# A change to a kernel

A Trainium2 kernel in raw Bass. Each change is traced through the code before it is run; then its result is given, and at the end why.

## The inputs

From the reference program:

~~~python
kernel_name = 'mk_flamingo_gated_d2_seqx_r8_1b7cf7'
~~~

The reference program's inputs, by name, type and shape:

~~~text
x: float32 [16, 128, 256]
ctx_2048: float32 [16, 128, 256]
mask_SxS2_bc0: bool [128, 128]
mask_BxS2_bk0: bool [16, 128]
g_xattn: float32 [2]
g_ffn: float32 [2]
L0_xattn_Wq: float32 [256, 256]
L0_xattn_bq: float32 [256]
L0_xattn_Wk: float32 [64, 256]
L0_xattn_bk: float32 [64]
L0_xattn_Wv: float32 [64, 256]
L0_xattn_bv: float32 [64]
L0_xattn_Wo: float32 [256, 256]
L0_xattn_bo: float32 [256]
L0_ffn_w_up: float32 [512, 256]
L0_ffn_w_down: float32 [256, 512]
L1_xattn_ln_w: float32 [256]
L1_xattn_ln_b: float32 [256]
L1_xattn_wq: float32 [2048, 256]
L1_xattn_wq_scale: float32 []
L1_xattn_q_in_scale: float32 [256]
L1_xattn_wqx: float32 [2048, 256]
L1_xattn_wqx_scale: float32 []
L1_xattn_qx_in_scale: float32 [256]
L1_xattn_wk: float32 [1024, 256]
L1_xattn_wk_scale: float32 []
L1_xattn_k_in_scale: float32 [256]
L1_xattn_wv: float32 [1024, 256]
L1_xattn_wv_scale: float32 []
L1_xattn_v_in_scale: float32 [256]
L1_xattn_w_kv_x: float32 [2048, 256]
L1_xattn_qln_w: float32 [128]
L1_xattn_qln_b: float32 [128]
L1_xattn_kln_w: float32 [128]
L1_xattn_kln_b: float32 [128]
L1_xattn_qxln_w: float32 [128]
L1_xattn_qxln_b: float32 [128]
L1_xattn_kxln_w: float32 [128]
L1_xattn_kxln_b: float32 [128]
L1_xattn_wproj: float32 [256, 4096]
L1_xattn_proj_w_scale: float32 []
L1_xattn_proj_in_scale: float32 []
L1_xattn_proj_smooth: float32 [4096]
L1_ffn_Wr: float32 [8, 256]
L1_ffn_Win: float32 [8, 512, 256]
L1_ffn_Wout: float32 [8, 256, 512]
~~~

## The kernel

This version passes the check below. Parts that the changes do not touch are left out, as marked.

~~~python
from contextlib import ExitStack
import numpy as np
import concourse.bass as bass
from concourse import mybir
from concourse.alu_op_type import AluOpType as ALU
ACT = mybir.ActivationFunctionType
AX = mybir.AxisListType.X
F32 = mybir.dt.float32
F16 = mybir.dt.float16
BF16 = mybir.dt.bfloat16
U16 = mybir.dt.uint16
U8 = mybir.dt.uint8
U32 = mybir.dt.uint32
I32 = mybir.dt.int32
P = 128
B = 16
D = 256
KD = D // P
# ... lines 19 to 22 left out
SLOT = 2 * D + 4
# ... lines 24 to 27 left out
        self.sem, self.per, self.lead = nc.alloc_semaphore(name), per, lead
    def prime(self, engine):
        engine.sem_inc(self.sem, self.per * self.lead)
    def at(self, i, k=None):
        return (i + self.lead) * self.per + (self.per if k is None else k)
class Chain:
    def __init__(self, nc, name, per):
        self.sem, self.per, self.name = nc.alloc_semaphore(name), per, name
    def start(self, engine, i):
        self.engine, self.i, self.n = engine, i, 0
    def link(self, instruction):
        instruction.then_inc(self.sem, 1)
        self.n += 1
        self.engine.wait_ge(self.sem, self.i * self.per + self.n)
    def end(self):
        assert self.n == self.per, f"chain {self.name}: {self.n} links"
class Pieces:
    def __init__(self, nc):
        self.nc, self.flags, self.pieces = nc, {}, {}
    def flag(self, name, owner, per=1, lead=1):
# ... lines 48 to 50 left out
    def piece(self, name, engine):
        def keep(f):
            self.pieces[(name, engine)] = f
            return f
        return keep
    def run(self, block, before, body, after, loop):
        for owner, hook in (("tensor", block.tensor), ("vector", block.vector), ("scalar", block.scalar),
                            ("gpsimd", block.gpsimd), ("sync", block.sync)):
            self.program(owner, hook, before, body, after, loop)
    def run_pipelined(self, block, orders, count, ahead, behind):
        def at(owner, i):
            return [(name, i + shift, *item) for name, shift, *item in orders(owner)]
# ... lines 63 to 87 left out
        name, _, item = word.partition(":")
# ... lines 89 to 94 left out
def prepare_common(nc, a):
# ... lines 96 to 106 left out
    t["blank"] = nc.alloc_sbuf_tensor("blank_slot", [P, SLOT], F16)
    t["slots"] = nc.dram_tensor("slots", [SLOTS, SLOT], F16, kind="Internal").ap()
    t["picked"] = nc.dram_tensor("picked", [2 * B * P, D], F32, kind="Internal").ap()
    number = nc.alloc_sbuf_tensor("token_number", [P, B], I32)
    loaded, made, cast, gated = (nc.alloc_semaphore(n) for n in ("common_loaded", "ident_made", "common_cast", "gates_made"))
    with nc.Block() as block:
        @block.sync
        def _(e):
            for q in range(4):
                e.dma_start(t["x"][:, 4 * q:4 * q + 4, :],
                            a["x"][4 * q:4 * q + 4].rearrange("b p d -> p b d")).then_inc(loaded, 16)
        @block.gpsimd
        def _(e):
# ... lines 120 to 130 left out
            e.iota(number[:, :], pattern=[[P, B]], base=0, channel_multiplier=1).then_inc(made, 1)
            e.memset(t["blank"][:, 0:2 * D], 0.0)
            e.memset(t["blank"][:, :].bitcast(F32)[:, D:D + 1], NOWHERE)
            e.memset(t["blank"][:, :].bitcast(F32)[:, D + 1:D + 2], 0.0).then_inc(made, 1)
# ... lines 135 to 138 left out
        def _(e):
            for n, g in enumerate((a["g_xattn"], a["g_ffn"])):
                e.dma_start(t["gates"][:, 2 * n:2 * n + 2],
                            g.unsqueeze(0).to_broadcast([P, 2])).then_inc(loaded, 16)
# ... lines 143 to 168 left out
def layer0(nc, a, t, ctx):
# ... lines 170 to 188 left out
    psum = [ctx.enter_context(nc.psum_tensor(f"ps0_{n}", [P, 512], F32)) for n in range(8)]
# ... lines 190 to 195 left out
    with nc.Block() as block:
        @block.sync
        def _(e):
            e.dma_start(bq[:, :], a["bq"]).then_inc(early, 16)
            e.dma_start(bo[:, :], a["bo"].unsqueeze(0).to_broadcast([P, D])).then_inc(early, 16)
            e.dma_start(wq[:, :, :], a["WqT"].rearrange("(k p) n -> p k n", p=P)).then_inc(early, 16)
            e.dma_start(causal8[:, :], a["causal"]).then_inc(early, 16)
            e.dma_start(pad8[:, :, :], a["padding"].unsqueeze(0).to_broadcast([P, B, P])).then_inc(early, 16)
# ... lines 204 to 207 left out
            e.dma_start(bv[:, :], a["bv"].unsqueeze(0).to_broadcast([P, G0 * HD0])).then_inc(wdone, 16)
# ... lines 209 to 234 left out
    def _(e, i):
        e.wait_ge(summed, 1)
        e.matmul(F1[:, 0:2], t["ones"][:, :], steps[:, 0, :], start=True, stop=True).then_inc(summed, 1)
    @s.piece("made", "tensor")
    def _(e, i):
        e.wait_ge(summed, 3)
        e.wait_ge(late, 16 * 7)
    @s.piece("late", "vector")
    def _(e, i):
        chain = Chain(nc, "w0_chain", 10)
# ... lines 245 to 263 left out
    S = psum[1:5]
    O = psum[5]
    stats = sb("stats_p", [P, 6])
    mv = sb("mv_p", [P, 2])
    spare = sb("spare", [P, 1])
    rstd = sb("rstd_p", [P, 1])
# ... lines 270 to 299 left out
    sig = s.flag
# ... lines 301 to 323 left out
    def _(e, i):
        c_p1.start(e, i)
        c_p1.link(e.bn_stats(stats[:, :], x[:, i, :]))
        e.memset(spare[:, :], 0.0)
        e.bn_aggr(mv[:, :], stats[:, :]).then_inc(p_stat.sem, 1)
        c_p1.end()
    c_p1g = Chain(nc, "c_p1g", 1)
    @s.piece("P1", "gpsimd")
    def _(e, i):
        c_p1g.start(e, i)
        e.wait_ge(p_stat.sem, p_stat.at(i))
        c_p1g.link(e.tensor_tensor(rstd[:, :], mv[:, 1:2], t["eps"][:, 0:1], ALU.add))
        e.tensor_tensor(rstd[:, :], rstd[:, :], t["half"][:, 0:1], ALU.pow).then_inc(p_rstd.sem, 1)
        e.wait_ge(pe_v.sem, pe_v.at(i - 1))
        e.tensor_copy(cT[:, :, :], ctxT[:, :, bass.ds(i * P, P)]).then_inc(p_ctx.sem, 1)
        c_p1g.end()
    @s.piece("XB", "gpsimd")
    def _(e, i):
        e.wait_ge(p_xn.sem, p_xn.at(i))
        e.tensor_tensor(x[:, i, :], x[:, i, :], gbo[:, :], ALU.add).then_inc(g_bias.sem, 1)
    @s.piece("P2", "vector")
    def _(e, i):
        e.wait_ge(p_rstd.sem, p_rstd.at(i))
        e.tensor_scalar(xn[:, :], x[:, i, :], mv[:, 0:1], rstd[:, 0:1], ALU.subtract, ALU.mult).then_inc(p_xn.sem, 1)
    @s.piece("P2", "tensor")
    def _(e, i):
        e.wait_ge(p_xn.sem, p_xn.at(i))
        e.wait_ge(p_v32.sem, p_v32.at(i - 1))
        for k in range(KD):
            last = e.transpose(xt_ps[:, k * P:(k + 1) * P], xn[:, k * P:(k + 1) * P], ident[:, :])
        last.then_inc(pe_xT.sem, 1)
    @s.piece("P2", "scalar")
    def _(e, i):
        e.wait_ge(pe_xT.sem, pe_xT.at(i))
        e.activation(xnT[:, :, :].rearrange("p k t -> p (k t)"), xt_ps[:, 0:D], ACT.Copy).then_inc(p_xT.sem, 1)
# ... lines 359 to 378 left out
    def _(e, i):
        e.wait_ge(a_part.sem, a_part.at(i))
        for hi, bias, n in ((Q_HI, bq, 0), (K_HI, bk, 2)):
            for m in range(KD):
                last = e.scalar_tensor_tensor(qk_part[:, hi + 1, m, :], xt_ps[:, (n + m) * P:(n + m + 1) * P],
                                              bias[:, m:m + 1], qk_part[:, hi, m, :], ALU.add, ALU.subtract)
# ... lines 385 to 388 left out
    def _(e, i):
        e.wait_ge(p_part.sem, p_part.at(i))
        for n, (q, k) in enumerate(((Q_HI, K_HI), (Q_LO, K_HI), (Q_HI, K_LO))):
            for j in range(4):
                e.dma_start(qk_in[n * GP:(n + 1) * GP, :, j * KD:(j + 1) * KD, :],
                            qk_part[j * GP:(j + 1) * GP, q:k + 1:k - q, :, :]).then_inc(d_stack.sem, 16)
# ... lines 395 to 404 left out
    def _(e, i):
        e.wait_ge(d_stack.sem, d_stack.at(i))
        e.wait_ge(pe_S.sem, pe_S.at(i - 1))
        for r in range(R0 // 2, R0):
            last = e.activation(kb[:, :, r, :], qk_in[:, 1, :, :], ACT.Copy, scale=pick[0:GS, r:r + 1])
        last.then_inc(a_in.sem, 1)
    @s.piece("P4", "tensor")
    def _(e, i):
        e.wait_ge(p_part.sem, p_part.at(i))
        for k in range(KD):
            last = e.matmul(xt_ps[:, 0:G0 * HD0], cT[:, k, :], wv[:, k, :], start=(k == 0), stop=(k == KD - 1))
        last.then_inc(pe_v.sem, 1)
    @s.piece("P4v", "vector")
    def _(e, i):
        e.wait_ge(pe_v.sem, pe_v.at(i))
        e.tensor_tensor(v32[:, :, 0, :], xt_ps[:, 0:G0 * HD0].rearrange("p (g d) -> p g d", g=G0),
                        bv[:, :].rearrange("p (g d) -> p g d", g=G0), ALU.add).then_inc(p_v32.sem, 1)
    c_v = Chain(nc, "c_v0", 1)
    @s.piece("P4w", "vector")
    def _(e, i):
# ... lines 425 to 427 left out
        twice = v32[:, :, :, :].to_broadcast([P, G0, 2, HD0])
        c_v.link(e.tensor_copy(vp[:, 0, :, :, 0, :], twice))
        e.tensor_copy(vp[:, 1, :, :, 0, :], vp[:, 0, :, :, 0, :])
        e.tensor_tensor(vp[:, 0, :, :, 1, :], twice, vp[:, 0, :, :, 0, :], ALU.subtract).then_inc(p_v.sem, 1)
        c_v.end()
    @s.piece("S", "tensor")
# ... lines 434 to 442 left out
    def _(e, i, g):
        e.wait_ge(pe_S.sem, pe_S.at(i, g + 1))
        e.tensor_reduce(nmax[:, g, :], S[g % 4][:, :].rearrange("p (r t) -> p r t", r=R0), AX, ALU.max,
                        negate=True).then_inc(v_max.sem, 1)
    @s.piece("S", "scalar")
    def _(e, i, g):
        e.wait_ge(v_max.sem, v_max.at(i, g + 1))
        for r in range(R0):
            last = e.activation(prob[:, g % 4, r, :], S[g % 4][:, r * P:(r + 1) * P], ACT.Exp,
                                bias=nmax[:, g, r:r + 1], accum_out=rowsum[:, g, r:r + 1])
        last.then_inc(a_exp.sem, 1)
    @s.piece("R", "vector")
    def _(e, i, g):
        e.wait_ge(a_exp.sem, a_exp.at(i, g + 1))
        e.reciprocal(rinv[:, g, :], rowsum[:, g, :]).then_inc(v_inv.sem, 1)
    @s.piece("R", "gpsimd")
    def _(e, i, g):
        e.wait_ge(v_inv.sem, v_inv.at(i, g + 1))
        e.tensor_tensor(prob[:, g % 4, :, :], prob[:, g % 4, :, :], spread(rinv[:, g, :], P),
                        ALU.mult).then_inc(g_norm.sem, 1)
    @s.piece("T", "tensor")
    def _(e, i, g):
        e.wait_ge(g_norm.sem, g_norm.at(i, g + 1))
        for r in range(R0):
            last = e.transpose(S[g % 4][:, r * P:(r + 1) * P], prob[:, g % 4, r, :], ident[:, :])
        last.then_inc(pe_T.sem, 1)
    @s.piece("T", "scalar")
    def _(e, i, g):
        e.wait_ge(pe_T.sem, pe_T.at(i, g + 1))
        e.activation(probT[:, 0, g % 4, :], S[g % 4][:, :], ACT.Copy).then_inc(a_PT.sem, 1)
    @s.piece("T", "vector")
    def _(e, i, g):
        e.wait_ge(a_PT.sem, a_PT.at(i, g + 1))
        e.tensor_tensor(probT[:, 1, g % 4, :], S[g % 4][:, :], probT[:, 0, g % 4, :], ALU.subtract).then_inc(v_PT.sem, 1)
    @s.piece("V", "tensor")
    def _(e, i, g):
# ... lines 479 to 485 left out
        for part in range(2):
            m = e.matmul(O[GP * j:GP * j + GP, :], vp[:, part, g, :, :, :].rearrange("p a b d -> p (a b d)"),
                         probT[:, part, g % 4, :], start=(part == 0), stop=(part == 1), tile_position=(0, GP * j))
# ... lines 489 to 491 left out
    def _(e, i, g):
        if g % 4 == 3:
            e.wait_ge(pe_O.sem, pe_O.at(i, g // 4 + 1))
            n = g // 4
            e.wait_ge(v_oT.sem, v_oT.at(i - 1) if n == 0 else v_oT.at(i, 1))
            e.activation(o_hi[:, :], O[:, :], ACT.Copy).then_inc(a_oh.sem, 1)
    @s.piece("Vs", "vector")
    def _(e, i, g):
        if g % 4 == 3:
# ... lines 501 to 503 left out
            e.scalar_tensor_tensor(oT[:, n, :, :].rearrange("p r t -> p (r t)"), o_hi[:, :], low_row[:, 0:1],
                                   O[:, :], ALU.mult, ALU.add).then_inc(v_oT.sem, 1)
    @s.piece("W", "tensor")
    def _(e, i):
        e.wait_ge(v_oT.sem, v_oT.at(i))
        e.wait_ge(a_hT.sem, a_hT.at(i - 1))
        for half in range(2):
            for r in range(R0):
                for part in range(2):
                    last = e.matmul(F0[:, 0:D], oT[:, half, r, :], wo[:, part, half, r, :],
                                    start=(half == r == part == 0), stop=(half == 1 and r == R0 - 1 and part == 1))
        last.then_inc(pe_W.sem, 1)
    @s.piece("Wv", "vector")
    def _(e, i):
        e.wait_ge(pe_W.sem, pe_W.at(i))
        e.wait_ge(g_bias.sem, g_bias.at(i))
        e.scalar_tensor_tensor(x[:, i, :], F0[:, 0:D], out_gate[:, 0:1], x[:, i, :], ALU.mult, ALU.add).then_inc(v_x1.sem, 1)
    c_f1 = Chain(nc, "c_f1", 1)
    @s.piece("F1", "vector")
    def _(e, i):
# ... lines 524 to 529 left out
        c_f1.end()
    c_f1g = Chain(nc, "c_f1g", 1)
    @s.piece("F1", "gpsimd")
    def _(e, i):
        c_f1g.start(e, i)
        e.wait_ge(f_stat.sem, f_stat.at(i))
        c_f1g.link(e.tensor_tensor(rstd_f[:, :], mv_f[:, 1:2], t["eps"][:, 0:1], ALU.add))
        e.tensor_tensor(rstd_f[:, :], rstd_f[:, :], t["half"][:, 0:1], ALU.pow).then_inc(f_rstd.sem, 1)
        c_f1g.end()
    @s.piece("F2", "vector")
    def _(e, i):
        e.wait_ge(f_rstd.sem, f_rstd.at(i))
        e.tensor_scalar(yn[:, :], x[:, i, :], mv_f[:, 0:1], rstd_f[:, 0:1], ALU.subtract,
                        ALU.mult).then_inc(f_yn.sem, 1)
    @s.piece("F2", "tensor")
    def _(e, i):
        e.wait_ge(f_yn.sem, f_yn.at(i))
        for k in range(KD):
            last = e.transpose(F0[:, k * P:(k + 1) * P], yn[:, k * P:(k + 1) * P], ident[:, :])
        last.then_inc(pe_yT.sem, 1)
    @s.piece("F2", "scalar")
    def _(e, i):
        e.wait_ge(pe_yT.sem, pe_yT.at(i))
        e.activation(ynT[:, :, :].rearrange("p k t -> p (k t)"), F0[:, 0:D], ACT.Copy).then_inc(a_yT.sem, 1)
    @s.piece("F3", "tensor")
    def _(e, i):
        e.wait_ge(a_yT.sem, a_yT.at(i))
        e.wait_ge(v_x2.sem, v_x2.at(i - 1))
        for k in range(KD):
            last = e.matmul(F1[:, 0:D], ynT[:, k, :], had1[:, k, :], start=(k == 0), stop=(k == KD - 1))
        last.then_inc(pe_h1.sem, 1)
    def quantise(e, chain, src, width, norm, c, rnd, out, done):
# ... lines 562 to 574 left out
        e.tensor_scalar(out, rnd, MAGIC, None, ALU.subtract).then_inc(done.sem, 1)
    c_f3 = Chain(nc, "c_f3", 5)
    @s.piece("F3q", "vector")
    def _(e, i):
        c_f3.start(e, i)
        e.wait_ge(pe_h1.sem, pe_h1.at(i))
        quantise(e, c_f3, F1[:, 0:D], D, D**-0.5, 0, rnd1[:, :], q1[:, :], v_q1)
        c_f3.end()
    @s.piece("F4", "tensor")
    def _(e, i):
        e.wait_ge(v_q1.sem, v_q1.at(i))
        for k in range(KD):
            last = e.transpose(F0[:, k * 64:(k + 1) * 64].bitcast(BF16), q1[:, k * P:(k + 1) * P], ident_b[:, :])
        last.then_inc(pe_q1.sem, 1)
    @s.piece("F4u", "tensor")
    def _(e, i):
        e.wait_ge(a_q1.sem, a_q1.at(i))
        for k in range(KD):
            last = e.matmul(F1[:, :], q1T[:, k, :], wup[:, k, :], start=(k == 0), stop=(k == KD - 1))
        last.then_inc(pe_up.sem, 1)
    c_f4 = Chain(nc, "c_f4", 1)
    @s.piece("F4", "scalar")
    def _(e, i):
        e.wait_ge(pe_q1.sem, pe_q1.at(i))
        e.activation(q1T[:, :, :].rearrange("p k t -> p (k t)"), F0[:, 0:P].bitcast(BF16), ACT.Copy).then_inc(a_q1.sem, 1)
    @s.piece("F4u", "scalar")
    def _(e, i):
        c_f4.start(e, i)
        e.wait_ge(pe_up.sem, pe_up.at(i))
        c_f4.link(e.activation(up[:, :], F1[:, :], ACT.Relu))
        e.activation(hid[:, :, :].rearrange("p k n -> p (k n)"), up[:, :], ACT.Square).then_inc(a_hid.sem, 1)
        c_f4.end()
    c_f4v = Chain(nc, "c_f4v", 2)
    @s.piece("F4", "vector")
    def _(e, i):
        c_f4v.start(e, i)
        c_f4v.link(e.tensor_scalar(quant[:, 3:4], quant[:, 0:1], w_scale[:, 0:1], 1.0 / 127.0, ALU.mult, ALU.mult))
        c_f4v.link(e.tensor_tensor(quant[:, 7:8], quant[:, 3:4], quant[:, 3:4], ALU.mult))
        c_f4v.end()
    c_f5 = Chain(nc, "c_f5", 1)
    @s.piece("F5v", "gpsimd")
    def _(e, i):
# ... lines 617 to 620 left out
        c_f5.link(e.tensor_tensor(fly[:, 1:4:2, :], hid[:, 0:4:2, :], hid[:, 1:4:2, :], ALU.subtract))
        e.tensor_tensor(hid[:, 0:2, :], fly[:, 0:2, :], fly[:, 2:4, :], ALU.add)
        e.tensor_tensor(hid[:, 2:4, :], fly[:, 0:2, :], fly[:, 2:4, :], ALU.subtract).then_inc(g_fly.sem, 1)
        c_f5.end()
    @s.piece("F5", "tensor")
    def _(e, i):
        e.wait_ge(g_fly.sem, g_fly.at(i))
        for k in range(KF):
            last = e.transpose(F0[:, k * P:(k + 1) * P], hid[:, k, :], ident[:, :])
        last.then_inc(pe_hT.sem, 1)
    @s.piece("F5", "scalar")
    def _(e, i):
        e.wait_ge(pe_hT.sem, pe_hT.at(i))
        e.wait_ge(pe_h2.sem, pe_h2.at(i - 1))
        e.activation(hidT[:, :, :].rearrange("p k t -> p (k t)"), F0[:, :], ACT.Copy).then_inc(a_hT.sem, 1)
    @s.piece("F6", "tensor")
    def _(e, i):
        e.wait_ge(a_hT.sem, a_hT.at(i))
        for k in range(KF):
            last = e.matmul(F1[:, k * P:(k + 1) * P], hidT[:, k, :], had2[:, :], start=True, stop=True)
        last.then_inc(pe_h2.sem, 1)
    c_f6 = Chain(nc, "c_f6", 6)
    @s.piece("F6q", "vector")
    def _(e, i):
        c_f6.start(e, i)
        e.wait_ge(pe_h2.sem, pe_h2.at(i))
        quantise(e, c_f6, F1[:, :], FF, FF**-0.5, 4, rnd2[:, :], q2[:, :], v_q2)
        c_f6.end()
    @s.piece("F7", "tensor")
    def _(e, i):
        e.wait_ge(v_q2.sem, v_q2.at(i))
        for k in range(KF):
            last = e.transpose(F1[:, k * 64:(k + 1) * 64].bitcast(BF16), q2[:, k * P:(k + 1) * P], ident_b[:, :])
        last.then_inc(pe_q2.sem, 1)
    @s.piece("F7d", "tensor")
    def _(e, i):
        e.wait_ge(a_q2.sem, a_q2.at(i))
        for k in range(KF):
            last = e.matmul(F1[:, 0:D], q2T[:, k, :], wdn[:, k, :], start=(k == 0), stop=(k == KF - 1))
        last.then_inc(pe_dn.sem, 1)
    @s.piece("F7", "scalar")
    def _(e, i):
        e.wait_ge(pe_q2.sem, pe_q2.at(i))
        e.activation(q2T[:, :, :].rearrange("p k t -> p (k t)"), F1[:, 0:2 * P].bitcast(BF16),
                     ACT.Copy).then_inc(a_q2.sem, 1)
    c_f7 = Chain(nc, "c_f7", 2)
    @s.piece("F7v", "vector")
    def _(e, i):
# ... lines 669 to 674 left out
        c_f7.end()
    def body(owner, i):
        return [(name, i + shift, *item) for name, shift, *item in order(ORDER0[owner])]
    def some(owner, i):
        return [step for step in body(owner, i) if 0 <= step[1] < B]
    def before(owner):
        return [(n, 0) for n in ("P1", "P2", "XB", "P3", "P3h", "P3v", "P3s", "P4", "P4v", "late", "P3k")] + [
            ("S", 0, 0), ("S", 0, 1), ("R", 0, 0)] + some(owner, 0) + [("made", 0)] + some(owner, 1)
    def after(owner):
        return some(owner, B - 1) + some(owner, B) + some(owner, B + 1)
    with nc.Block() as block:
        s.run(block, before, body, after, (2, B - 1))
G1, HD1 = 8, 128
J = 4
# ... lines 689 to 691 left out
F8_MAX = 448.0
F8_TINY = 2.0**-6
F8_SHIFT = 1.5 * 2.0**4
EXPONENT = 0x7F80
FILLS = 36
class Parting:
# ... lines 698 to 713 left out
            e.dma_start(self.like(n, src), src).then_inc(self.got[n % self.ring], 16)
    def wait_load(self, e, n):
        e.wait_ge(self.got[n % self.ring], 16 * (n // self.ring + 1))
    def wait_high(self, e, n):
        e.wait_ge(self.high, n + 1)
    def wait_low(self, e, n):
        e.wait_ge(self.low, n + 1)
    def high_part(self, scalar, n):
        part, factor = self.items[n][2][0], self.items[n][3]
        scalar.activation(part, self.like(n, part), ACT.Copy, scale=factor).then_inc(self.high, 1)
    def low_part(self, vector, n):
# ... lines 725 to 734 stand in the diff
def rounds(text, b, known):
    steps = []
    for j in range(J):
        for word in text.split():
            word, _, only = word.partition("@")
            if only and int(only.rstrip("+-")) != j:
                continue
            shift = only.count("+") - only.count("-") if only else word.count("+") - word.count("-")
            name, _, item = word.rstrip("+-").partition(":")
            items = (int(item),) if item else ()
            if only:
                if not known or 0 <= b + shift < B:
                    steps.append((name, b + shift, J * b + j) + items)
            elif not known or 0 <= J * b + j + shift < J * B:
                steps.append((name, J * b + j + shift, b + (j + shift) // J, (j + shift) % J) + items)
    return steps
def layer1_attention(nc, a, t, ctx):
# ... lines 752 to 755 left out
    wb = sb("w_proj_in", [P, KD, 2, J * W1], F16)
    wp = sb("w_proj_out", [P, 2, 32, D], F16)
    cx = sb("ctx_parts", [P, KD, 2, B * P], F16)
# ... lines 759 to 776 left out
    for name, k, c0, w, sc, centred in items:
        parts = [wb[:, k, hl, :].rearrange("p (j c) -> p j c", j=J)[:, :, c0:c0 + w] for hl in range(2)]
        work_items.append((a[name].rearrange("(k p) n -> p k n", p=P)[:, k, :], J * w, parts,
# ... lines 780 to 786 left out
    with nc.sbuf_tensor("raw1", [P, NRAW, 2048], F32) as raw, nc.sbuf_tensor("head_sum", [P, NRAW, 16], F32) as head_sum:
# ... lines 788 to 797 left out
        with nc.Block() as block:
            @block.sync
            def _(e):
# ... lines 801 to 803 left out
                e.dma_start(wsc[:, :], a["w_scales"].unsqueeze(0).to_broadcast([P, 5])).then_inc(small, 16)
                e.dma_start(psc[:, :], a["proj_in_scale"].unsqueeze(0).to_broadcast([P, 1])).then_inc(small, 16)
# ... lines 806 to 808 left out
            @block.scalar
# ... lines 810 to 815 left out
            @block.gpsimd
            def _(e):
                e.sem_clear(t["spent"])
                for n, (_, width, _, _, centred) in enumerate(work_items):
                    if centred:
# ... lines 821 to 823 left out
                        e.tensor_tensor(byhead, byhead, spread(head_sum[:, n % NRAW, 0:heads], HD1),
                                        ALU.subtract).then_inc(centred_, 1)
                e.wait_ge(centred_, centred_before(len(work_items)))
            @block.vector
            def _(e):
                chain = Chain(nc, "w1_chain", 15 + centred_before(len(work_items)))
# ... lines 830 to 854 left out
                    e.tensor_scalar(m, m, 1.0 / HD1, None, ALU.mult).then_inc(meant, 1)
                ahead = 2
                for n in range(-ahead, len(work_items)):
                    if n + ahead < len(work_items) and work_items[n + ahead][4]:
                        mean(n + ahead)
                    if n >= 0:
                        parting.wait_high(e, n)
                        parting.low_part(e, n)
                chain.end()
                parting.wait_low(e, len(work_items) - 1)
    xq = sb("xq", [P, KD, 4, 2 * P], BF16)
# ... lines 866 to 875 stand in the diff
    hn = sb("heads_n", [P, 3, 4, HD1])
    hT = sb("headsT", [P, 3, 4, P])
    v = sb("v1", [P, 2, 2, HD1])
    nmax, rowsum, rinv = sb("nmax1", [P, 2, 4]), sb("rowsum1", [P, 2, 4]), sb("rinv1", [P, 2, 4])
    prob, probT = sb("prob1", [P, 2, 4, P]), sb("probT1", [P, 2, 4, P])
    wide2, cb, ce = sb("wide2", [P, 8, P], BF16), sb("cb", [P, 8, P], BF16), sb("ce", [P, 8, P], BF16)
    total2 = sb("total2", [P, 8, P], BF16)
    catq = sb("catq", [P, 8, P], BF16)
    sig = s.flag
    pe_A, a_st, g_r = sig("pe_A", "tensor", 4), sig("a_st", "scalar", 3), sig("g_r", "gpsimd", 3)
    v_n, pe_hT = sig("v_n", "vector", 3), sig("pe_headsT", "tensor", 3)
    a_hT, a_v = sig("a_headsT", "scalar", 3), sig("a_v", "scalar")
    pe_S, v_mx, a_ex = sig("pe_S1", "tensor", 2), sig("v_mx1", "vector", 2), sig("a_ex1", "scalar", 2)
# ... lines 889 to 900 stand in the diff
        c_r1.link(e.bn_stats(stats[:, :], x[:, bass.ds(b, 1), :].rearrange("p b d -> p (b d)")))
        e.memset(spare[:, :], 0.0)
        e.bn_aggr(mv[:, :], stats[:, :]).then_inc(r_stat.sem, 1)
        c_r1.end()
    @s.piece("RS", "gpsimd")
    def _(e, b, i):
        c_r1g.start(e, b)
        e.wait_ge(r_stat.sem, r_stat.at(b))
        c_r1g.link(e.tensor_tensor(rstd[:, :], mv[:, 1:2], t["one_eps"][:, 0:1], ALU.mult))
        c_r1g.link(e.tensor_tensor(rstd[:, :], rstd[:, :], t["eps_eps"][:, 0:1], ALU.add))
        e.tensor_tensor(rstd[:, :], rstd[:, :], t["half"][:, 0:1], ALU.pow).then_inc(r_rstd.sem, 1)
        c_r1g.end()
    @s.piece("RN", "vector")
# ... lines 914 to 921 stand in the diff
        e.wait_ge(r_e.sem, r_e.at(b - 1))
        if not (isinstance(i, int) and i < 0):
            e.wait_ge(v_PT.sem, v_PT.at(i, 1))
        for k in range(KD):
            last = e.transpose(S[0][:, k * P:(k + 1) * P], rows[:, k * P:(k + 1) * P], ident[:, :])
        last.then_inc(r_T.sem, 1)
# ... lines 928 to 960 stand in the diff
        if j == 0:
            e.wait_ge(r_xq.sem, r_xq.at(b))
        def project(out, which, c0, n):
            for k in range(KD):
                for hl in range(2):
                    last = e.matmul(out, xq[:, k, which, slot_at], wb[:, k, hl, w_at + c0:w_at + c0 + n],
                                    start=(k == 0 and hl == 0), stop=(k == KD - 1 and hl == 1))
            return last
        def project_context(out, c0, n):
            for k in range(KD):
                for part, hl in ((0, 0), (0, 1), (1, 0)):
                    last = e.matmul(out, cx[:, k, part, rows_at], wb[:, k, hl, w_at + c0:w_at + c0 + n],
                                    start=(k == 0 and part == hl == 0), stop=(k == KD - 1 and part == 1))
# ... lines 974 to 980 left out
        if n < 2:
            project(A[n][:, :], n, (Q_, QX_)[n], 512).then_inc(pe_A.sem, 1)
        else:
            project(A[n][:, 0:256], n, (K_, V_)[n - 2], 256)
            project_context(A[n][:, 256:512], (KX_, VX_)[n - 2], 256).then_inc(pe_A.sem, 1)
    @s.piece("ST", "scalar")
    def _(e, i, b, j, n):
        e.wait_ge(pe_A.sem, pe_A.at(i, PLACE[n]))
        for h in range(4):
            last = e.activation(squares[:, 4 * n + h, :], A[n][:, h * HD1:(h + 1) * HD1], ACT.Square, scale=HD1**-0.5,
                                accum_out=hss[:, 4 * n + h:4 * n + h + 1])
        last.then_inc(a_st.sem, 1)
    c_su = [Chain(nc, f"c_su{n}", 1) for n in range(3)]
    @s.piece("SU", "gpsimd")
    def _(e, i, b, j, n):
# ... lines 996 to 1000 left out
        c_su[n].end()
    @s.piece("N", "vector")
    def _(e, i, b, j, n):
        e.wait_ge(g_r.sem, g_r.at(i, PLACE[n]))
        e.tensor_tensor(hn[:, n, :, :], A[n][:, :].rearrange("p (h d) -> p h d", h=4),
                        spread(hr[:, 4 * n:4 * n + 4], HD1), ALU.mult).then_inc(v_n.sem, 1)
    @s.piece("TQ", "tensor")
    def _(e, i, b, j, n):
        e.wait_ge(v_n.sem, v_n.at(i, PLACE[n]))
        for h in range(4):
            last = e.transpose(A[n][:, h * P:(h + 1) * P], hn[:, n, h, :], ident[:, :])
        last.then_inc(pe_hT.sem, 1)
    @s.piece("TQ", "scalar")
    def _(e, i, b, j, n):
        e.wait_ge(pe_hT.sem, pe_hT.at(i, PLACE[n]))
        for h0, h1, c in (((0, 4, 0),), ((0, 4, 2),), ((0, 2, 4), (2, 4, 6)))[n]:
            last = e.activation(hT[:, n, h0:h1, :].rearrange("p h t -> p (h t)"), A[n][:, h0 * P:h1 * P],
                                ACT.Identity, bias=hln[:, c + 1:c + 2], scale=hln[:, c:c + 1])
        last.then_inc(a_hT.sem, 1)
    @s.piece("VE", "scalar")
    def _(e, i, b, j):
        e.wait_ge(pe_A.sem, pe_A.at(i))
        e.wait_ge(pe_O.sem, pe_O.at(i - 1))
        e.activation(v[:, 0, :, :].rearrange("p h d -> p (h d)"), A[3][:, 0:256], ACT.Copy, scale=wsc[:, 3:4])
        e.activation(v[:, 1, :, :].rearrange("p h d -> p (h d)"), A[3][:, 256:512], ACT.Copy,
                     scale=1.0 / CTX_UP).then_inc(a_v.sem, 1)
# ... lines 1027 to 1033 stand in the diff
            last = e.matmul(S[kind][:, h * P:(h + 1) * P], hT[:, kind, h, :], hT[:, 2, 2 * kind + h // 2, :],
                            start=True, stop=True)
        last.then_inc(pe_S.sem, 1)
    @s.piece("SC", "vector")
    def _(e, i, b, j, kind):
        e.wait_ge(pe_S.sem, pe_S.at(i, kind + 1))
        e.tensor_reduce(nmax[:, kind, :], S[kind][:, :].rearrange("p (h t) -> p h t", h=4), AX, ALU.max,
                        negate=True).then_inc(v_mx.sem, 1)
    @s.piece("SC", "scalar")
    def _(e, i, b, j, kind):
        e.wait_ge(v_mx.sem, v_mx.at(i, kind + 1))
        for h in range(4):
            last = e.activation(prob[:, kind, h, :], S[kind][:, h * P:(h + 1) * P], ACT.Exp,
                                bias=nmax[:, kind, h:h + 1], accum_out=rowsum[:, kind, h:h + 1])
        last.then_inc(a_ex.sem, 1)
    @s.piece("R", "vector")
    def _(e, i, b, j, kind):
        e.wait_ge(a_ex.sem, a_ex.at(i, kind + 1))
        e.reciprocal(rinv[:, kind, :], rowsum[:, kind, :]).then_inc(v_iv.sem, 1)
    @s.piece("R", "gpsimd")
    def _(e, i, b, j, kind):
        e.wait_ge(v_iv.sem, v_iv.at(i, kind + 1))
        e.tensor_tensor(prob[:, kind, :, :], prob[:, kind, :, :], spread(rinv[:, kind, :], P),
                        ALU.mult).then_inc(g_p.sem, 1)
    @s.piece("PT", "tensor")
    def _(e, i, b, j, kind):
        e.wait_ge(g_p.sem, g_p.at(i, kind + 1))
        for h in range(4):
            last = e.transpose(S[kind][:, h * P:(h + 1) * P], prob[:, kind, h, :], ident[:, :])
        last.then_inc(pe_PT.sem, 1)
    @s.piece("PT", "vector")
    def _(e, i, b, j, kind):
        e.wait_ge(pe_PT.sem, pe_PT.at(i, kind + 1))
        e.tensor_copy(probT[:, kind, :, :].rearrange("p h t -> p (h t)"), S[kind][:, :]).then_inc(v_PT.sem, 1)
    @s.piece("PV", "tensor")
    def _(e, i, b, j, kind):
        e.wait_ge(a_v.sem, a_v.at(i))
        e.wait_ge(v_PT.sem, v_PT.at(i, kind + 1))
        for g in range(2):
# ... lines 1073 to 1079 stand in the diff
        e.tensor_tensor(wide2[:, 4 * kind:4 * kind + 4, :], O[kind][:, :].rearrange("p (h t) -> p h t", h=4),
                        spread(inv_smooth[:, 4 * j + 16 * kind:4 * j + 16 * kind + 4], P), ALU.mult).then_inc(v_qm.sem, 1)
    @s.piece("Q", "vector")
# ... lines 1083 to 1098 stand in the diff
        n = 0
        for kind in range(2):
            for h in range(4):
                for hl in range(2):
                    last = e.matmul(A[1][:, 0:D], catq[:, 4 * kind + h, :], wp[:, hl, 4 * j + 16 * kind + h, :], start=(n == 0), stop=(n == 15))
                    n += 1
        last.then_inc(pe_out.sem, 1)
    @s.piece("O", "vector")
    def _(e, i, b, j):
        e.wait_ge(pe_out.sem, pe_out.at(i))
        row = x[:, bass.ds(b, 1), :].rearrange("p b d -> p (b d)")
        e.scalar_tensor_tensor(row, A[1][:, 0:D], out_gate[:, 0:1], row, ALU.mult, ALU.add).then_inc(v_x.sem, 1)
    filled = t["filled"] = nc.alloc_semaphore("slots_filled")
    @s.piece("blank", "sync")
    def _(e):
        for n in range(FILLS):
            rows = t["slots"].rearrange("(n q p) w -> n p q w", n=FILLS, p=P)[n]
            e.dma_start(rows, t["blank"][:, :].unsqueeze(1).to_broadcast(list(rows.shape))).then_inc(filled, 16)
# ... lines 1117 to 1124 stand in the diff
TILES = 2 * B // TS + NE - 1
WORD = 8
WORDS = -(-TILES // WORD)
SHELF = B * P
GROUP = 4
def layer1_experts(nc, a, t, out, ctx):
    def sb(name, shape, dt=F32):
        return ctx.enter_context(nc.sbuf_tensor(name, shape, dt))
    def sem(name):
        return nc.alloc_semaphore(name)
    x, gates, ident, token = t["x"], t["gates"], t["ident"], t["token"]
# ... lines 1136 to 1139 left out
    share = sb("share", [P, 2, B])
    owner = sb("tile_owner", [P, WORDS * WORD])
# ... lines 1142 to 1147 left out
    NG = B // GROUP
# ... lines 1149 to 1158 left out
    stats, mv, rstd = rb("stats_m", [P, 2, GROUP, 6]), rb("mv_m", [P, 2, GROUP, 2]), rb("rstd_m", [P, 2, GROUP])
    rows, u = rb("rows_m", [P, 2, GROUP, D]), rb("rowsT32", [P, 2, GROUP, KD, P])
    packet = rb("packet", [P, B, SLOT], F16)
    logit, same, hide, number = (rb(n, [P, GROUP, NE]) for n in ("logit", "same", "hide", "number"))
    first, second = rb("first", [P, GROUP, NE]), rb("second", [P, GROUP, NE])
    most, place = rb("most", [P, 2, B]), rb("place", [P, 2, GROUP])
    picks, before = rb("picks", [P, 2, GROUP, NE], BF16), rb("picks_before", [P, NG + 1, NE], BF16)
    tally = rb("tally", [P, 2, NE])
    shelf, pos = rb("shelf", [P, NE]), rb("pos", [P, GROUP, NE])
    at, at_u = rb("at", [P, 2, GROUP]), rb("at_u", [P, NG, 2, GROUP], U32)
    gap = rb("gap", [P, 3, B])
# ... lines 1170 to 1172 left out
    prior = rb("prior", [P, NE + 1, NE])
# ... lines 1174 to 1181 left out
    with nc.Block() as block:
        @block.sync
        def _(e):
            e.dma_start(wr[:, :, :], a["WrT"].rearrange("(k p) n -> p k n", p=P)).then_inc(s_small, 16)
            parting.load(e)
        @block.scalar
        def _(e):
# ... lines 1189 to 1191 left out
            for g in range(NG):
                for j in range(0, GROUP, 2):
# ... lines 1194 to 1199 left out
                    e.activation(packet[:, i:i + 2, 0:D], rows[:, g % 2, j:j + 2, :], ACT.Copy).then_inc(s_u, 1)
# ... lines 1201 to 1204 left out
        @block.gpsimd
        def _(e):
            def rates(g):
                e.wait_ge(s_stat, g + 1)
                e.tensor_tensor(rstd[:, g % 2, :], mv[:, g % 2, :, 1], t["eps"][:, 0:GROUP], ALU.add).then_inc(s_makes, 1)
                e.wait_ge(s_makes, makes + g + 1)
                e.tensor_tensor(rstd[:, g % 2, :], rstd[:, g % 2, :], t["half"][:, 0:GROUP], ALU.pow).then_inc(s_rstd, 1)
# ... lines 1212 to 1218 left out
            e.memset(reach[:, NE:NE + 1], float(NE * SHELF - 2 * B * P))
# ... lines 1220 to 1229 left out
            e.tensor_copy(packet[:, :, :].bitcast(F32)[:, :, D:D + 1].rearrange("p b o -> p (b o)"),
                          token[:, 0:B]).then_inc(s_makes, 1)
# ... lines 1232 to 1236 left out
            for g in range(NG):
# ... lines 1238 to 1241 left out
                for j in range(GROUP):
                    for which in range(2):
                        e.indirect_dma_start(
                            out=slots[:, :], out_offset=bass.IndirectOffsetOnAxis(ap=at_u[:, g, which, j:j + 1], axis=0),
                            in_=packet[:, GROUP * g + j, :], in_offset=None, bounds_check=NE * SHELF - 1,
                            oob_is_err=False).then_inc(s_sent, 16)
        @block.tensor
        def _(e):
            e.wait_ge(s_small, 16)
            def turn(g):
                for j in range(GROUP):
# ... lines 1253 to 1256 left out
                    for k in range(KD):
                        last = e.transpose(bank[2 * (g % 2) + j // 2][:, (j % 2 * KD + k) * P:(j % 2 * KD + k + 1) * P],
                                           rows[:, g % 2, j, k * P:(k + 1) * P], ident[:, :])
# ... lines 1260 to 1285 left out
        @block.vector
        def _(e):
            chain = Chain(nc, "c_route", 21 * NG + 13)
            chain.start(e, 0)
            def statistics(g):
# ... lines 1291 to 1293 left out
                for j in range(GROUP):
                    last = e.bn_aggr(mv[:, g % 2, j, :], stats[:, g % 2, j, :])
                last.then_inc(s_stat, 1)
            def normal(g):
                e.wait_ge(s_rstd, g + 1)
                for j in range(GROUP):
# ... lines 1300 to 1303 left out
                    e.tensor_scalar(rows[:, g % 2, j, :], x[:, i, :], mv[:, g % 2, j, 0:1], rstd[:, g % 2, j:j + 1],
                                    ALU.subtract, ALU.mult).then_inc(s_row, 1)
            def low_half(g):
                for j in range(0, GROUP, 2):
                    i = GROUP * g + j
                    e.wait_ge(s_u, i + 2)
                    e.tensor_tensor(packet[:, i:i + 2, D:2 * D], rows[:, g % 2, j:j + 2, :], packet[:, i:i + 2, 0:D],
                                    ALU.subtract).then_inc(s_lo, 1)
# ... lines 1312 to 1357 left out
            e.tensor_tensor(gap[:, 0, :], most[:, 1, :], most[:, 0, :], ALU.subtract).then_inc(s_gap, 1)
# ... lines 1359 to 1362 left out
            chain.link(e.tensor_scalar(tiles[:, :], tiles[:, :], MAGIC, None, ALU.subtract))
# ... lines 1364 to 1368 left out
            chain.link(e.tensor_reduce(owner[:, :], ge[:, :, 0:NE], AX, ALU.add))
# ... lines 1370 to 1373 left out
            chain.link(e.scalar_tensor_tensor(eights[0:1, :], owner[0:1, :], -1.0, eights[0:1, :], ALU.add, ALU.mult))
            e.tensor_scalar(owner[:, :], owner[:, :], -1.0, float(NE + 1), ALU.mult, ALU.add)
# ... lines 1376 to 1384 left out
            chain.end()
# ... lines 1386 to 1398 left out
    with nc.Block() as block:
        @block.sync
        def _(e):
            e.wait_ge(s_sent, 16 * 2 * B)
            for n in range(TILES):
# ... lines 1404 to 1407 left out
                e.dma_start(taken[:, n % RING, :, :],
                            slots[bass.ds(row, TR), :].rearrange("(s p) w -> p s w", p=P)).then_inc(got[n % RING], 16)
        @block.tensor
        def _(e):
# ... lines 1412 to 1426 left out
            def hidden(n):
                e.wait_ge(s_xT, n + 1)
                mine = expert(n)
                for m in range(KF):
                    if n >= 2 and m % 2 == 0:
                        e.wait_ge(s_h, 2 * (n - 2) + m // 2 + 1)
                    for k in range(KD):
                        for part, hl in ((0, 0), (0, 1), (1, 0)):
                            w = win[:, hl, bass.ds(mine, 1), k, m * P:(m + 1) * P].rearrange("p e n -> p (e n)")
                            last = e.matmul(Hb[2 * (n % 2) + m // 2][:, m % 2 * TR:(m % 2 + 1) * TR], w,
                                            xT[:, n % 2, part * KD + k, :],
                                            start=(k == 0 and part == hl == 0), stop=(k == KD - 1 and part == 1))
                    if m % 2:
                        last.then_inc(s_H, 1)
            def down(n):
# ... lines 1442 to 1444 left out
                for h in range(TS):
                    for m in range(KF):
                        if h == 0 and m % 2 == 0:
                            e.wait_ge(s_hh, 4 * n + 2 * (m // 2) + 2)
                        for part, hl in ((0, 0), (0, 1), (1, 0)):
                            w = wout[:, hl, bass.ds(mine, 1), m, :].rearrange("p e n -> p (e n)")
                            last = e.matmul(Yb[n % 2][:, h * D:(h + 1) * D], hh[:, n % 2, part, m, h * P:(h + 1) * P], w,
                                            start=(m == 0 and part == hl == 0), stop=(m == KF - 1 and part == 1))
# ... lines 1453 to 1462 left out
        @block.vector
        def _(e):
# ... lines 1465 to 1469 left out
            def aim(n):
# ... lines 1471 to 1473 left out
                e.tensor_scalar(other[:, n % RING, :], note[:, :, D + 1:D + 2].rearrange("p s o -> p (s o)"),
                                owner[:, n:n + 1], float(B * P), ALU.not_equal, ALU.mult).then_inc(s_to, 1)
# ... lines 1476 to 1478 left out
            def parts(n):
                if n >= 2:
                    e.wait_ge(s_Y, n - 1)
                for q in range(2):
# ... lines 1483 to 1486 left out
                    e.tensor_tensor(hh[:, n % 2, 1, two, :], h32[:, n % 2, two, :], hh[:, n % 2, 0, two, :],
                                    ALU.subtract).then_inc(s_hh, 1)
# ... lines 1489 to 1495 left out
        @block.scalar
# ... lines 1497 to 1512 left out
        @block.gpsimd
        def _(e):
            for n in range(TILES):
                e.wait_ge(s_y, n + 1)
                e.wait_ge(s_to, 2 * n + 2)
                for h in range(TS):
                    e.indirect_dma_start(
                        out=picked[:, :], out_offset=bass.IndirectOffsetOnAxis(ap=to[:, n % RING, h:h + 1], axis=0),
# ... lines 1521 to 1524 left out
    s_back, s_sum, s_store = [sem(f"z_back{n}") for n in range(B // STEP)], sem("z_sum"), sem("z_store")
    with nc.Block() as block:
        @block.sync
        def _(e):
            for n in range(RING):
                e.wait_ge(put[n], 16 * TS * len(range(n, TILES, RING)))
            for n in range(B // STEP):
                for which in range(2):
                    rows = picked.rearrange("(w b p) d -> w p b d", w=2, p=P)
                    e.dma_start(back[:, which, STEP * n:STEP * (n + 1), :],
                                rows[which, :, STEP * n:STEP * (n + 1), :]).then_inc(s_back[n], 16)
# ... lines 1536 to 1539 left out
            e.wait_ge(s_store, 16 * (B // STEP))
# ... lines 1541 to 1569 left out
def lay_out(v):
# ... lines 1571 to 1590 left out
    rows = np.arange(P)
# ... lines 1592 to 1619 left out
~~~

## The check

Each version is built for the chip and then run in the instruction-level simulator with its race detector on. The run must end, and the outputs must be finite and agree with the reference within bounds. A version can fail by a data race, a semaphore race, a deadlock, NaN or inf, wrong values, a read of memory that it has not written, or a refusal by the build. The simulator fills memory that was never written with NaN and refuses most reads of bytes that still belong to an earlier tile.

## Change 1, to the kernel above

~~~diff
--- before.py
+++ after.py
@@ -725,10 +725,10 @@
         (high, low), factor = self.items[n][2], self.items[n][3]
         vector.scalar_tensor_tensor(low, self.like(n, low), factor, high, ALU.mult, ALU.subtract).then_inc(self.low, 1)
 ORDER1 = {
-    "tensor": "PT:1- A:2+ SC:0 SC:1 A:0+ O-- PV:1- A:1+ PT:0 TQ:2+ A:3+ RT@2++ PV:0 TQ:0+ TQ:1+",
-    "vector": "PT:1- QS-- RU@2+ SC:0 SC:1 N:2+ R:0 RN@2++ O-- R:1 RS@1++ RQ@1+ QM:1- PT:0 N:0+ N:1+ Q- QM:0",
-    "scalar": "ST:2+ SC:0 SC:1 ST:0+ VE ST:1+ TQ:2+ RE@2++ TQ:0+ TQ:1+ RA:0@3++ RA:1@0+",
-    "gpsimd": "SU:2+ R:0 R:1 SU:0+ SU:1+ RS@1++ RP@1+ QA-",
+    "tensor": "A:2+ SC:0 SC:1 A:0+ O-- PV:1- A:1+ PT:0 TQ:2+ A:3+ RT@0++ PV:0 TQ:0+ PT:1 TQ:1+",
+    "vector": "SC:0 SC:1 N:2+ R:0 O-- R:1 RN@0++ RQ:0@0+ RQ:1@1+ RQ:2@2+ RS@3+++ QM:1- PT:0 N:0+ N:1+ PT:1 Q- QM:0",
+    "scalar": "ST:2+ SC:0 SC:1 VE ST:0+ ST:1+ TQ:2+ RE@0++ TQ:0+ TQ:1+ RA:0@0++ RA:1@1++ RA:2@2++ RA:3@3++",
+    "gpsimd": "SU:2+ R:0 R:1 SU:0+ SU:1+ RS@3+++",
     "sync": "",
 }
 PLACE = {2: 1, 0: 2, 1: 3, 3: 4}
@@ -866,10 +866,6 @@
     stats, mv, rstd, spare = sb("stats_r", [P, 6]), sb("mv_r", [P, 2]), sb("rstd_r", [P, 1]), sb("spare_r", [P, 1])
     rows, rowsT = sb("rows_n", [P, D]), sb("rowsT_n", [P, KD, P])
     yr, yb, ye, yt = (sb(n, [P, 8, P], BF16) for n in ("y_rows", "yb", "ye", "yt"))
-    def float8_grid(e, chain, y, b16, e16):
-        chain.link(e.tensor_scalar(b16, y, F8_MAX, -F8_MAX, ALU.min, ALU.max))
-        chain.link(e.tensor_scalar(e16.bitcast(U16), b16.bitcast(U16), EXPONENT, None, ALU.bitwise_and))
-        return e.tensor_scalar(e16, e16, F8_TINY, F8_SHIFT, ALU.max, ALU.mult)
     s = Pieces(nc)
     A, S, O = bank[0:4], bank[4:6], bank[6:8]
     squares, hss, hr = sb("squares", [P, 12, HD1], BF16), sb("head_squares", [P, 12]), sb("head_rstd", [P, 12])
@@ -889,12 +885,11 @@
     v_iv, g_p = sig("v_iv1", "vector", 2), sig("g_p1", "gpsimd", 2)
     pe_PT, v_PT = sig("pe_PT1", "tensor", 2), sig("v_PT1", "vector", 2)
     v_qm = sig("v_qm", "vector", 2)
-    v_grid, g_add = sig("v_grid", "vector"), sig("g_add", "gpsimd")
     pe_O, v_q, pe_out, v_x = sig("pe_O1", "tensor", 2), sig("v_catq", "vector"), sig("pe_out", "tensor"), sig("v_x3", "vector", 1, 3)
     r_stat, r_rstd, r_n = sig("r_stat", "vector"), sig("r_rstd", "gpsimd"), sig("r_n", "vector")
     r_T, r_e, r_u = sig("r_T", "tensor"), sig("r_e", "scalar"), sig("r_u", "scalar")
-    r_grid, r_add, r_xq = sig("r_grid", "vector"), sig("r_add", "gpsimd"), sig("r_xq", "vector")
-    c_r1, c_r1g, c_r3 = Chain(nc, "c_r1", 1), Chain(nc, "c_r1g", 2), Chain(nc, "c_r3", 2)
+    r_clip, r_xq = sig("r_clip", "vector"), sig("r_xq", "vector")
+    c_r1, c_r1g, c_r3 = Chain(nc, "c_r1", 1), Chain(nc, "c_r1g", 2), Chain(nc, "c_r3", 3)
     @s.piece("RS", "vector")
     def _(e, b, i):
         c_r1.start(e, b)
@@ -914,8 +909,8 @@
     def _(e, b, i):
         e.wait_ge(r_rstd.sem, r_rstd.at(b))
         e.wait_ge(r_T.sem, r_T.at(b - 1))
-        e.tensor_scalar(rows[:, :], x[:, bass.ds(b, 1), :].rearrange("p b d -> p (b d)"), mv[:, 0:1], rstd[:, 0:1],
-                        ALU.subtract, ALU.mult).then_inc(r_n.sem, 1)
+        e.scalar_tensor_tensor(rows[:, :], x[:, bass.ds(b, 1), :].rearrange("p b d -> p (b d)"), mv[:, 0:1],
+                               rstd[:, 0:1].to_broadcast([P, D]), ALU.subtract, ALU.mult).then_inc(r_n.sem, 1)
     @s.piece("RT", "tensor")
     def _(e, b, i):
         e.wait_ge(r_n.sem, r_n.at(b))
@@ -928,33 +923,35 @@
     @s.piece("RE", "scalar")
     def _(e, b, i):
         e.wait_ge(r_T.sem, r_T.at(b))
+        e.wait_ge(r_u.sem, r_u.at(b - 1))
         e.activation(rowsT[:, :, :].rearrange("p k t -> p (k t)"), S[0][:, 0:D], ACT.Copy).then_inc(r_e.sem, 1)
     @s.piece("RA", "scalar")
-    def _(e, b, i, k):
+    def _(e, b, i, q):
         e.wait_ge(r_e.sem, r_e.at(b))
-        e.wait_ge(r_grid.sem, r_grid.at(b - 1))
-        for c in range(4):
+        e.wait_ge(r_clip.sem, r_clip.at(b - 1))
+        k = q // 2
+        for c in range(2 * (q % 2), 2 * (q % 2) + 2):
             last = e.activation(yr[:, 4 * k + c, :], rowsT[:, k, :], ACT.Identity,
                                 bias=row_b[:, k, c:c + 1], scale=row_w[:, k, c:c + 1])
-        if k == KD - 1:
+        if q == 3:
             last.then_inc(r_u.sem, 1)
     @s.piece("RQ", "vector")
-    def _(e, b, i):
-        c_r3.start(e, b)
-        e.wait_ge(r_u.sem, r_u.at(b))
-        float8_grid(e, c_r3, yr[:, :, :], yb[:, :, :], ye[:, :, :]).then_inc(r_grid.sem, 1)
-        c_r3.end()
-    @s.piece("RP", "gpsimd")
-    def _(e, b, i):
-        e.wait_ge(r_grid.sem, r_grid.at(b))
-        e.tensor_tensor(yt[:, :, :], yb[:, :, :], ye[:, :, :], ALU.add).then_inc(r_add.sem, 1)
-    @s.piece("RU", "vector")
-    def _(e, b, i):
-        e.wait_ge(r_add.sem, r_add.at(b))
-        if not (isinstance(b, int) and b < 2):
-            e.wait_ge(pe_A.sem, pe_A.at(J * (b - 2) + J - 1))
-        e.tensor_tensor(xq[:, :, :, bass.ds(b % 2 * P, P)].rearrange("p k s t -> p (k s) t"), yt[:, :, :],
-                        ye[:, :, :], ALU.subtract).then_inc(r_xq.sem, 1)
+    def _(e, b, i, q):
+        if q == 0:
+            c_r3.start(e, b)
+            e.wait_ge(r_u.sem, r_u.at(b))
+            e.tensor_scalar(yb[:, :, :], yr[:, :, :], F8_MAX, -F8_MAX, ALU.min, ALU.max).then_inc(r_clip.sem, 1)
+            e.wait_ge(r_clip.sem, r_clip.at(b))
+            c_r3.link(e.tensor_scalar(ye[:, :, :].bitcast(U16), yb[:, :, :].bitcast(U16), EXPONENT, None, ALU.bitwise_and))
+        if q == 1:
+            c_r3.link(e.tensor_scalar(ye[:, :, :], ye[:, :, :], F8_TINY, F8_SHIFT, ALU.max, ALU.mult))
+            c_r3.link(e.tensor_tensor(yt[:, :, :], yb[:, :, :], ye[:, :, :], ALU.add))
+        if q == 2:
+            if not (isinstance(b, int) and b < 2):
+                e.wait_ge(pe_A.sem, pe_A.at(J * (b - 2) + J - 1))
+            e.tensor_tensor(xq[:, :, :, bass.ds(b % 2 * P, P)].rearrange("p k s t -> p (k s) t"), yt[:, :, :],
+                            ye[:, :, :], ALU.subtract).then_inc(r_xq.sem, 1)
+            c_r3.end()
     @s.piece("A", "tensor")
     def _(e, i, b, j, n):
         rows_at, slot_at, w_at = bass.ds(b * P, P), bass.ds(b % 2 * P, P), j * W1
@@ -1027,7 +1024,7 @@
     @s.piece("SC", "tensor")
     def _(e, i, b, j, kind):
         e.wait_ge(a_hT.sem, a_hT.at(i))
-        if kind == 0 and j == J - 1 and not (isinstance(b, int) and b + 2 >= B):
+        if kind == 0 and j == 1 and not (isinstance(b, int) and b + 2 >= B):
             e.wait_ge(r_e.sem, r_e.at(b + 2))
         e.wait_ge(v_PT.sem, v_PT.at(i - 1, kind + 1))
         for h in range(4):
@@ -1073,7 +1070,7 @@
             last = e.matmul(O[kind][:, g * 2 * P:(g + 1) * 2 * P], v[:, kind, g, :],
                             probT[:, kind, 2 * g:2 * g + 2, :], start=True, stop=True)
         last.then_inc(pe_O.sem, 1)
-    c_q = Chain(nc, "c_q", 2)
+    c_q = Chain(nc, "c_q", 4)
     @s.piece("QM", "vector")
     def _(e, i, b, j, kind):
         e.wait_ge(pe_O.sem, pe_O.at(i, kind + 1))
@@ -1083,16 +1080,12 @@
     def _(e, i, b, j):
         c_q.start(e, i)
         e.wait_ge(v_qm.sem, v_qm.at(i))
-        float8_grid(e, c_q, wide2[:, :, :], cb[:, :, :], ce[:, :, :]).then_inc(v_grid.sem, 1)
+        c_q.link(e.tensor_scalar(cb[:, :, :], wide2[:, :, :], F8_MAX, -F8_MAX, ALU.min, ALU.max))
+        c_q.link(e.tensor_scalar(ce[:, :, :].bitcast(U16), cb[:, :, :].bitcast(U16), EXPONENT, None, ALU.bitwise_and))
+        c_q.link(e.tensor_scalar(ce[:, :, :], ce[:, :, :], F8_TINY, F8_SHIFT, ALU.max, ALU.mult))
+        c_q.link(e.tensor_tensor(total2[:, :, :], cb[:, :, :], ce[:, :, :], ALU.add))
+        e.tensor_tensor(catq[:, :, :], total2[:, :, :], ce[:, :, :], ALU.subtract).then_inc(v_q.sem, 1)
         c_q.end()
-    @s.piece("QA", "gpsimd")
-    def _(e, i, b, j):
-        e.wait_ge(v_grid.sem, v_grid.at(i))
-        e.tensor_tensor(total2[:, :, :], cb[:, :, :], ce[:, :, :], ALU.add).then_inc(g_add.sem, 1)
-    @s.piece("QS", "vector")
-    def _(e, i, b, j):
-        e.wait_ge(g_add.sem, g_add.at(i))
-        e.tensor_tensor(catq[:, :, :], total2[:, :, :], ce[:, :, :], ALU.subtract).then_inc(v_q.sem, 1)
     @s.piece("O", "tensor")
     def _(e, i, b, j):
         e.wait_ge(v_q.sem, v_q.at(i))
@@ -1117,8 +1110,8 @@
     def part(owner, first, last):
         return [step for b in range(first, last) for step in rounds(ORDER1[owner], b, True)]
     with nc.Block() as block:
-        s.run(block, lambda owner: ([("blank",)] if owner == "sync" else []) + part(owner, -2, 1),
-              lambda owner, b: rounds(ORDER1[owner], b, False), lambda owner: part(owner, B - 2, B + 1), (1, B - 2))
+        s.run(block, lambda owner: ([("blank",)] if owner == "sync" else []) + part(owner, -3, 1),
+              lambda owner, b: rounds(ORDER1[owner], b, False), lambda owner: part(owner, B - 3, B + 1), (1, B - 3))
 W_UP = 64.0
 TS = 2
 TR = TS * P
~~~

### Trace

1. Hunks, in the diff's order.
- ORDER1: `PT:1` moves from next round to its own round on tensor and vector. RT, RE and RN move to round j=0 of b for batch b+2. RS moves to j=3 for batch b+3. RA splits into four quarters, RQ into three. RU, RP, QA and QS go, and VE precedes `ST:0+`.
- `float8_grid` is removed.
- Flags: `v_grid`, `g_add`, `r_grid`, `r_add` go, `r_clip` comes, and `c_r3` is per 3.
- RN becomes `scalar_tensor_tensor` (rows, mv, rstd).
- RE/RA/RQ: rowsT, yr, yb, ye, yt, xq, with new waits on `r_u` and `r_clip`.
- SC tensor: the `r_e` wait moves from j=3 to j=1 (bank S[0]).
- `c_q` is per 4, and Q takes the whole grid on vector (cb, ce, total2, catq).
- `s.run`: prologue from b=-3, loop (1, B-3), epilogue from B-3.

2. Parsing in `rounds`. `RQ:0@0+` partitions at "@" into `RQ:0` and `0+`: j=0, shift 1, items (0,). The step is `("RQ", b+1, J*b+j, 0)`, matching `def _(e, b, i, q)`. `RS@3+++` gives shift 3. RA, RN, RE and RT also match.

3. Coverage. `part(owner, -3, 1)` runs b=-3..0. RS handles batch 0 at b=-3, 1 at -2, 2 at -1 and 3 at 0. The loop starts at b=1 with RS of 4 and, if its end is exclusive as the epilogue's start suggests, stops at b=12 with RS of 15. The epilogue b=13..16 drops shifts beyond B. RN/RT/RE/RA give batch 0 at b=-2, and RQ gives batch 0 at b=-1. Every batch appears once.

4. RS and RN: can mv or rstd be overwritten early? Vector order is RS(0) at b=-3 j=3, RN(0) at b=-2 j=0, RS(1) at b=-2 j=3, RN(1) at b=-1 j=0. RN(b) waits `r_rstd.at(b)`, so gpsimd has read mv before the next bn_aggr. Gpsimd writes rstd only after `r_stat.at(b+1)`, incremented by a bn_aggr behind RN(b) on the vector queue, strict FIFO by the Trainium skill's TensorE page. `rows` is guarded by `r_T.at(b-1)`. O updates x of batches at or behind b, while RS and RN read b+3 and b+2. No overlap.

5. Is the new RN legal and equal? `(x - mv) * rstd`, with rstd as a [P, D] zero-step read in SBUF, starting in the same quadrant as x. The scalar is one fp32 [P,1]. The value equals the former tensor_scalar. Closed.

6. RE and RA. RE(b) waits `r_u.at(b-1)`. For batch 0 that is (−1+1)+1=1, the prime. For batch 3, at b=1 j=0, it needs 4, the increment of RA:3(2) at b=0 j=3. RA(b) waits `r_clip.at(b-1)`. RA:0(3) at b=1 j=0 needs RQ:0(2), issued by vector in that same round. RQ:0(2) needs `r_u.at(2)`, from the end of the previous round. No cycle arises from those two. yr is read only by the clip, whose completion is `r_clip`, so overwriting it is safe.

7. RQ split and `c_r3`. q=0: the clip, then a wait for `r_clip.at(b)`, then link 1. q=1: links 2 and 3. q=2: subtract, then `end()` with n=3=per. The chain object keeps i and n between pieces, and all three are emitted for the same batch inside one b, in the loop too. Does another batch touch yb or ye in between? RQ:0 of the next batch comes a whole b later on the same queue. Each read of ye or yt follows a linked wait. Closed.

8. xq slots. RQ:2 at (b, j=2) writes slot (b+1)%2 after `pe_A.at(J*(b-1)+3)`. For batch 2, b=1, that is pe_A.at(3), the final reads of batch 0. The readers of batch b use the other slot. A for batch b+1, j=0 is issued at (b, j=3) and waits `r_xq.at(b+1)`, produced one round earlier. Batches 0 and 1 skip the wait and their slots are fresh.

9. Bank S[0] under RT. At i=J*b, RT waits `v_PT.at(i, 1)`, so vector's PT:0 copy has left S[0]. The exp and nmax reads precede PT:0 through v_mx, a_ex and g_p. RE then reads S[0], and the next tensor writer is SC:0 at j=1, which waits `r_e.at(b+2)`. Does SC:0 at b=0, j=0, with no such wait, hit RE(1)? It waits `a_hT.at(0)`, whose scalar increments are issued in round -1. Scalar ran RE(1) in round -4 and RA:0(1) made it wait for `r_e.at(1)`. Ordered. The epilogue skips the wait only where no RT exists.

10. PT:1 in its own round. pe_PT, g_p and v_PT increments still alternate kind 0, kind 1. SC:1(i+1) waits `v_PT.at(i, 2)`, at the end of round i. PV:1(i) in round i+1 reads probT[1]. Can vector's PT:1(i+1) overwrite it? It waits `pe_PT.at(i+1, 2)`, and tensor's PT:1(i+1) comes after PV:1(i), with matmuls completing in order. O[1]: PV:1(i) waits v_PT.at(i,2), which follows QM:1(i-1) on vector. O[0]: PV:0(i) waits PT:0(i), after QM:0(i-1). Closed.

11. Q on vector. At round i, Q(i-1) needs v_qm of both kinds: QM:0 from round i-1 and QM:1- earlier in round i. QM:0(i) follows Q, whose first link waits for the clip's completion, so wide2[0:4] is read first. Vector's O-- waits `pe_out.at(i-2)` before Q overwrites catq. Four links match per 4, and `v_q` comes from the last subtract. Tensor O(i-2) waits only v_q of the previous round. A[1] was drained because SC(i) waited `a_hT.at(i)` first.

12. Cycle check of round i.
- Tensor reaches PV:1- with v_q(i-2), v_PT(i-1) and a_v(i-1), all from round i-1.
- Scalar's VE waits `pe_O.at(i-1)`, so it gets past. ST:0+, ST:1+ and TQ:2+ then follow.
- Vector's N:2+ needs ST:2+ and SU:2+, both first in line. R:0 and R:1 need exps ahead of VE. RN needs RS from the previous round, and RQ:0 needs the scalar's previous round.
- QM:1- needs PV:1-, PT:0 needs gpsimd R:0, N:0+ and N:1+ need ST:0+ and ST:1+.
- Tensor RT needs PT:0 and RN. TQ:0+ precedes PT:1, as N:0+ precedes vector's PT:1. QM:0 needs PV:0, which needs VE(i).
- Gpsimd's RS at j=3 needs vector's RS, which waits on no later step.
No cycle. The waits at the head of A (974 to 980) are left out; they are unchanged and the A-to-O-to-TQ sequence on tensor is the same.

13. Removed names: every printed use of `g_add`, `v_grid`, `r_add`, `r_grid` and `float8_grid` is gone. The bf16 adds move from gpsimd to vector, with fp32 compute and the same bf16 outputs. The rounding trick is unchanged. SBUF does not grow.

14. Weighing. No fault was found in order, counts, slots or coverage. The riskiest access is RT's early write into S[0] at j=0, closed by `v_PT.at(i, 1)` and by SC's `j == 1` wait on `r_e.at(b + 2)`. Next is the yr overwrite, closed by `r_clip.at(b - 1)`. Remaining doubt lies in the omitted A waits. The forecast is a pass.

Verdict before the run: it passes the check (chance of passing: 88 in 100).

### Result

The version passed the check. It also gave the right result on a Trainium2 chip.

## Why change 1 passed

A near version failed with a data race:

~~~text
RaceCondition: Single-core race (core 0)
READ(rowsT_n) without proper synchronization with prior op WRITE(rowsT_n) which is Activation instruction #902, but this READ is only synchronized with Activation instructions through #901.
Prior Instruction I-5572 : ACT Activation wait:S[r_T]>=2 out=[dt.float32@rowsT_n_set:[[256, 128], [1, 256]]] in=[dt.float32@ps1_4_set:[[512, 128], [1, 256]], 0, 1, 0] func=ActivationFunctionType.Copy  update:S[r_e]++1
[cut]
~~~

From that version to this one:

~~~diff
--- before.py
+++ after.py
@@ -924,7 +924,9 @@
     def _(e, b, i):
         e.wait_ge(r_T.sem, r_T.at(b))
+        e.wait_ge(r_u.sem, r_u.at(b - 1))
         e.activation(rowsT[:, :, :].rearrange("p k t -> p (k t)"), S[0][:, 0:D], ACT.Copy).then_inc(r_e.sem, 1)
     @s.piece("RA", "scalar")
     def _(e, b, i, q):
+        e.wait_ge(r_e.sem, r_e.at(b))
         e.wait_ge(r_clip.sem, r_clip.at(b - 1))
         k = q // 2
~~~

`rowsT` is where it could most easily break. RE writes it on ScalarE, and four RA pieces on the same engine read it, the first of them in the same round. `e.wait_ge(r_e.sem, r_e.at(b))` in RA makes the engine wait for its own copy. The near version lacks that line.

Its message names the write by `wait:S[r_T]>=2`. With lead 1 and per 1, `r_T.at(0)` is 2, so this is RE of batch 0. The reader is likely `RA:0` of that batch. Its only remaining wait, `r_clip.at(-1)`, equals 1 and is met by the prime, so the read is ordered only through #901.

The rule comes from the message: between two Activation instructions, order on the queue does not count as completion. The Trainium skill's VectorE page reports real stale reads between back-to-back instructions, and one such case on ScalarE.

The other added line, `e.wait_ge(r_u.sem, r_u.at(b - 1))` in RE, guards the reverse direction. RA of one batch must have finished reading `rowsT` before the next RE overwrites it. Removing that line alone was not run.

The trace in hindsight. The forecast was right. Step 6 comes closest: it counts `r_u.at(b-1)` correctly (1 for batch 0, 4 for batch 3) and closes `yr` through `r_clip`. It never tests `rowsT`, neither RA's read after RE's write nor the overwrite by the next RE, so the risk the near version shows was left unexamined. Step 14 accordingly ranks S[0] and `yr` as riskiest.



Step 3 rested on an assumed exclusive loop end, and steps 12 and 14 on the waits left out at the head of A. The pass settles these for the simulator, and the correct chip result agrees.

To carry over. When pieces on one engine are split or moved, check each producer and reader pair on that engine for a semaphore wait or an explicit drain in both directions (read after write, and overwrite after read), and, where the earlier access exists, check that the wait is not already met by the prime.
